# A change to a kernel

A Trainium2 kernel in raw Bass. Each change is traced through the code before it is run; then its result is given, and at the end why.

## The inputs

From the reference program:

~~~python
kernel_name = 'mk_perceiver_d1_seqx_r4_7b1e54'
~~~

The reference program's inputs, by name, type and shape:

~~~text
x: float32 [32, 32, 256]
ctx_1024: float32 [32, 257, 256]
mask_1x1xSxS2_ik1: int32 [1, 1, 32, 257]
L0_xattn_Wq: float32 [256, 256]
L0_xattn_bq: float32 [256]
L0_xattn_Wk: float32 [256, 256]
L0_xattn_bk: float32 [256]
L0_xattn_Wv: float32 [256, 256]
L0_xattn_bv: float32 [256]
L0_xattn_Wo: float32 [256, 256]
L0_xattn_bo: float32 [256]
L0_attn_W_Q: float32 [256, 256]
L0_attn_W_K: float32 [256, 256]
L0_attn_W_V: float32 [256, 256]
L0_attn_W_O: float32 [256, 256]
L0_ffn_router_w: float32 [256, 8]
L0_ffn_w0_kernel: float32 [8, 256, 1368]
L0_ffn_w1_kernel: float32 [8, 256, 1368]
L0_ffn_wo_kernel: float32 [8, 1368, 256]
~~~

## The kernel

This version passes the check below. Parts that the changes do not touch are left out, as marked.

~~~python
from contextlib import ExitStack
import concourse.bass as bass
from concourse import mybir
F32 = mybir.dt.float32
F32R = mybir.dt.float32r
I32 = mybir.dt.int32
ALU = mybir.AluOpType
ACT = mybir.ActivationFunctionType
X = mybir.AxisListType.X
P = 128
B, S, D = 32, 32, 256
SC = 257
NH, DH = 16, 16
KH = D // P
BT = P // S
TT = B // BT
HG = P // S
G = NH // HG
E, CAP = 8, 32
HF = 1368
HT = -(-HF // P)
SL = TT * CAP
WF = 3
SP_ = SL // P
EPS = 1e-5
RW, RH = 4, 3
EQ = 4
NT = EQ * HT
MASKED = -1e20
NC_ = 128 + 128 + 16 + 8 + 8 + 32 + 4 + 8 + 8 + 256
def constants():
    import numpy as np
    p = np.arange(P)
    ident = np.eye(P)
    before = (p[:, None] < p[None, :])
    freq = np.float32(10000.0) ** (np.float32(-2.0) * np.arange(DH // 2, dtype=np.float32) / np.float32(DH))
    angle = (p % S).astype(np.float32)[:, None] * freq
    cos, sin = np.cos(angle), np.sin(angle)
    causal = np.where(np.arange(S)[None, :] <= (p % S)[:, None], 0.0, -1e30)
    block = (p % 64)[:, None] // DH == np.arange(HG)
    expert = np.broadcast_to(np.arange(E) - E, (P, E))
    first_slot = np.broadcast_to(CAP * np.arange(E), (P, E))
    slot = np.broadcast_to(np.arange(E * CAP), (P, E * CAP))
    parts = [ident, before, np.repeat(cos, 2, 1), sin, -sin, causal, block, expert, first_slot, slot]
    table = np.concatenate([np.asarray(t, np.float32) for t in parts], 1)
    assert table.shape == (P, NC_)
    return table
def build(nc, x, ctx_in, mask, weights, xbq, xbk, xbv, xbo, router, w0, w1, wo, table, out):
    with ExitStack() as stack:
        program(nc, stack, x, ctx_in, mask, weights, xbq, xbk, xbv, xbo, router, w0, w1, wo, table, out)
def program(nc, stack, x, ctx_in, mask, weights, xbq, xbk, xbv, xbo, router, w0, w1, wo, table, out):
    def sb(name, shape, dt=F32, scope=stack):
        return scope.enter_context(nc.sbuf_tensor(name, shape, dt))
    def f(ap):
        return ap.bitcast(F32)
    tab = sb("tab", [P, NC_])
    at = [0]
    def column(n):
        at[0] += n
        return tab[:, at[0] - n:at[0]]
    ident, before = column(P), column(P)
    cos16, sin8, nsin8 = column(DH), column(DH // 2), column(DH // 2)
    causal, block, expert_no, first_slot, slot_no = column(S), column(HG), column(E), column(E), column(E * CAP)
    ones = sb("ones", [P, P])
    half = sb("half", [P, TT])
    WT_hi = sb("WT_hi", [P, 8, KH, D], F32R)
    WT_lo = sb("WT_lo", [P, 8, KH, D], F32R)
    x_sb = sb("x_sb", [P, TT, D])
    stat_all = sb("stat_all", [P, TT, NH, 2])
    crossed = ExitStack()
    O_all = sb("O_all", [P, TT, D], scope=crossed)
    VL_all = sb("VL_all", [P, TT, D], scope=crossed)
    crossed.close()
    y_hi, y_lo = sb("y_hi", [P, TT, D], F32R), sb("y_lo", [P, TT, D], F32R)
    bias_col = sb("bias_col", [P, 3 * KH])
    bq_col, bk_col, bv_col = (bias_col[:, KH * i:KH * i + KH] for i in range(3))
    bo_row = sb("bo_row", [P, D])
    router_sb = sb("router_sb", [P, KH, E])
    C_all = sb("C_all", [P, TT, E * CAP])
    XT_hi = sb("XT_hi", [P, KH, E, SL], F32R)
    XT_lo = sb("XT_lo", [P, KH, E, SL], F32R)
    early = ExitStack()
    mask_i = sb("mask_i", [P, SC], I32, early)
    mask_add = sb("mask_add", [P, SC], scope=early)
    QT = sb("QT", [P, KH, TT * P], scope=early)
    KLT = sb("KLT", [P, KH, B], scope=early)
    ctx_raw = sb("ctx_raw", [P, 4, KH, D], scope=early)
    prep = ExitStack()
    bias_raw = sb("bias_raw", [3 * KH, P], scope=prep)
    xn = sb("xn", [P, TT, D], scope=prep)
    bn = sb("bn", [P, TT, 6], scope=prep)
    mv = sb("mv", [P, TT, 2], scope=prep)
    rstd = sb("rstd", [P, TT], scope=prep)
    xnT_hi = sb("xnT_hi", [P, KH, TT * P], F32R, prep)
    xnT_lo = sb("xnT_lo", [P, KH, TT * P], F32R, prep)
    last_raw = sb("last_raw", [B, D], scope=prep)
    lastT_hi = sb("lastT_hi", [P, KH, B, S], F32R, prep)
    lastT_lo = sb("lastT_lo", [P, KH, B, S], F32R, prep)
    w_raw = sb("w_raw", [P, 8, KH, D], scope=prep)
    prep.close()
    ctxT_hi = sb("ctxT_hi", [P, 2, KH, 2 * P], F32R, early)
    ctxT_lo = sb("ctxT_lo", [P, 2, KH, 2 * P], F32R, early)
    KT = sb("KT", [P, 2, KH, SC + 1], scope=early)
    V = sb("V", [P, 4, 2, D], scope=early)
    Qb = sb("Qb", [P, 2, KH, HG, S], scope=early)
    Sc = sb("Sc", [P, 2, G, SC + 1], scope=early)
    Pr = sb("Pr", [P, 2, G, SC + 1], scope=early)
    nmax = sb("nmax", [P, 2, G], scope=early)
    PT = sb("PT", [P, 2, 2, G, P], scope=early)
# ... lines 110 to 144 left out
    CT = sb("CT", [P, TT, 2, P])
# ... lines 146 to 149 left out
    Y = sb("Y", [P, TT, 2, D])
    fin = sb("fin", [P, 4, D])
    bank = stack.enter_context(nc.psum_tensor("bank", [P, 8, 512], F32))
    bk = [bank[:, i, :] for i in range(8)]
    names = """const_in x_in bias_in bo_in last_in w_made w_hi w_lo router_in mask_in xbo_done
# ... lines 155 to 163 left out
        r_x_made r_x_kept diag_zero
        split_act split_dve split_pool h_made gelu_done h_done hhi_done hlo_done y_made
        y_read_act y_read_dve ct_made ct_read comb_made fin_done out_done hi2 turns_ve turns_po""".split()
    sm = {n: stack.enter_context(nc.semaphore(n)) for n in names}
    w_in = [stack.enter_context(nc.semaphore(f"w_in{i}")) for i in range(8)]
    ctx_in_sem = [stack.enter_context(nc.semaphore(f"ctx_in{i}")) for i in range(4)]
    CH = [(0, 4), (4, 8), (8, HT)]
    raw_in = [stack.enter_context(nc.semaphore(f"raw_in{i}")) for i in range(len(CH))]
    def width(t):
        return min(P, HF - t * P)
    def product3(pe, dst, a_hi, a_lo, b_hi, b_lo, first, last):
        pe.matmul(dst, a_hi, b_lo, start=first, stop=False)
        pe.matmul(dst, a_lo, b_hi, start=False, stop=False)
        return pe.matmul(dst, a_hi, b_hi, start=False, stop=last)
# ... lines 178 to 180 left out
    def free_slot(eng, n):
        if n >= 8:
            eng.wait_ge(sm["first_act"], n - 7)
            if any(by_dve[:n - 7]):
                eng.wait_ge(sm["first_dve"], sum(by_dve[:n - 7]))
    NS = len(slots)
    RAW_DMAS = [3, 3, 4]
    def split_ready(eng, e, t):
        for c, (t0, t1) in enumerate(CH):
            if t == t0:
                eng.wait_ge(raw_in[c], 16 * RAW_DMAS[c] * (e + 1))
    def exists(n, count):
        return not isinstance(n, int) or 0 <= n < count
    def beyond(n, least):
        return not isinstance(n, int) or n >= least
    def one(n):
        return slice(n, n + 1) if isinstance(n, int) else bass.ds(n, 1)
    def tile_of(array, t):
        return array[:, one(t), :].rearrange("p a n -> p (a n)")
    def halves(ap):
        return ap.rearrange("p (k n) -> p k n", k=KH)
    def front(t):
        return bk[1] if isinstance(t, int) and t == TT - 1 else bk[2]
    def back(t):
        return bk[5] if isinstance(t, int) and t == TT - 1 else bk[6]
    def values_of(t):
        return Vs[:, int(isinstance(t, int) and t == TT - 1)]
    BATCHES = [(0, TT - 2), (TT - 2, TT)]
    def late_weights(j, u):
        return {0: (3, 4), 1: (5, 6), 2: (7,)}.get(u, ()) if isinstance(j, int) and j == 0 else ()
    def pipeline(step):
        def run(eng):
            for j in range(3):
                step(j)
            with eng.Fori(3, TT - 1) as j:
                step(j)
            step(TT - 1)
        return run
    def wait_freed(eng, name, half_, n, ring):
        eng.wait_ge(sm[name], NT * half_ + max(n - ring + 1, 0) + 1)
    def done(half_, n):
        return NT * half_ + n + 2
    block_ = stack.enter_context(nc.Block())
    @block_.sync
    def _(sp):
        def load_weight(i):
            sp.dma_start(w_raw[:, i, :, :], weights[i].rearrange("(o p) n -> p o n", p=P)).then_inc(w_in[i], 16)
        sp.dma_start(tab[:, :], table).then_inc(sm["const_in"], 16)
        for i in range(WF):
            load_weight(i)
        sp.dma_start(last_raw[:, :], ctx_in[:, SC - 1, :]).then_inc(sm["last_in"], 16)
        for i, vec in enumerate((xbq, xbk, xbv)):
            sp.dma_start(bias_raw[KH * i:KH * i + KH, :], vec.rearrange("(k p) -> k p", p=P)).then_inc(sm["bias_in"], 16)
        sp.dma_start(x_sb[:, :, :], x.rearrange("(j b) s d -> (b s) j d", b=BT)).then_inc(sm["x_in"], 16)
        sp.dma_start(bo_row[:, :], xbo.rearrange("(a n) -> a n", a=1).broadcast_to([P, D])).then_inc(sm["bo_in"], 16)
        for h in range(HG):
            sp.dma_start(mask_i[h * S:(h + 1) * S, :], mask[0, 0]).then_inc(sm["mask_in"], 16)
        def load_ctx(j, first):
            for u in range(4):
                b = 4 * j + u
                if not first:
                    sp.wait_ge(sm["ctx_turned"], b - 3)
                src = ctx_in[bass.ds(b, 1), 0:2 * P, :] if not isinstance(b, int) else ctx_in[b:b + 1, 0:2 * P, :]
                sp.dma_start(ctx_raw[:, u, :, :], src.rearrange("a (t p) d -> p (a t) d", p=P)).then_inc(ctx_in_sem[u], 16)
        load_ctx(0, True)
        for i in range(WF, 8):
            load_weight(i)
        sp.dma_start(router_sb[:, :, :], router.rearrange("(k p) e -> p k e", p=P)).then_inc(sm["router_in"], 16)
        with sp.Fori(1, TT) as j:
            load_ctx(j, False)
        def load_expert(e, first):
            for c, (t0, t1) in enumerate(CH):
                if not first:
                    for s in ("split_act", "split_dve", "split_pool"):
                        sp.wait_ge(sm[s], HT * (e - 1) + t1 + 1)
                a, z = t0 * P, min(t1 * P, HF)
                for n, w in enumerate((w0, w1)):
                    src = w[bass.ds(e, 1), :, a:z] if not first else w[e:e + 1, :, a:z]
                    sp.dma_start(raw01[:, n, :, a:z], src.rearrange("a (k p) n -> p (a k) n", p=P)).then_inc(raw_in[c], 16)
                full = z // P * P
                src = wo[bass.ds(e, 1), a:full, :] if not first else wo[e:e + 1, a:full, :]
                sp.dma_start(raw2[:, t0:full // P, :], src.rearrange("a (t p) n -> p (a t) n", p=P)).then_inc(raw_in[c], 16)
                if full < z:
                    src = wo[bass.ds(e, 1), full:z, :] if not first else wo[e:e + 1, full:z, :]
                    sp.dma_start(raw2[0:z - full, HT - 1, :], src.rearrange("a p n -> p (a n)")).then_inc(raw_in[c], 16)
        sp.wait_ge(sm["o_read"], B)
        sp.wait_ge(sm["stats_moved"], B)
        load_expert(0, True)
        with sp.Fori(1, E) as e:
            load_expert(e, False)
        out_v = out.rearrange("(j b) s d -> (b s) j d", b=BT)
        for j in range(TT):
            sp.wait_ge(sm["fin_done"], j + 1)
            sp.dma_start(out_v[:, j, :], fin[:, j % 4, :]).then_inc(sm["out_done"], 16)
        sp.wait_ge(sm["out_done"], 16 * TT)
    @block_.tensor
    def _(pe):
        pe.wait_ge(sm["const_in"], 16)
        for n, (kind, i) in enumerate(slots):
            dst = bk[n % 8]
            free_slot(pe, n)
            if kind == "bias":
                pe.wait_ge(sm["bias_in"], 48)
                last = pe.transpose(dst[:, 0:3 * KH], bias_raw[:, :], ident[0:3 * KH, 0:3 * KH])
            elif kind == "w":
                pe.wait_ge(w_in[i], 16)
                for k in range(KH):
                    for o in range(KH):
                        last = pe.transpose(dst[:, k * D + o * P:k * D + (o + 1) * P],
                                            w_raw[:, i, o, k * P:(k + 1) * P], ident)
            elif kind == "xT":
                pe.wait_ge(sm["ln1_done"], 2 * i + 2)
                for k in range(KH):
                    for j in range(2):
                        last = pe.transpose(dst[:, k * D + j * P:k * D + (j + 1) * P],
                                            xn[:, 2 * i + j, k * P:(k + 1) * P], ident)
            elif kind == "q":
                t, n0 = i // 2, i % 2 * 512
                if i == 0:
                    pe.wait_ge(sm["first_act"], n)
                    pe.wait_ge(sm["first_dve"], sum(by_dve[:n]))
                for k in range(KH):
                    last = product3(pe, dst, WT_hi[:, 0, k, t * P:(t + 1) * P], WT_lo[:, 0, k, t * P:(t + 1) * P],
                                    xnT_hi[:, k, n0:n0 + 512], xnT_lo[:, k, n0:n0 + 512], k == 0, k == KH - 1)
            elif kind == "lastT":
                pe.wait_ge(sm["last_in"], 16)
                for k in range(KH):
                    last = pe.transpose(dst[:, k * B:(k + 1) * B], last_raw[:, k * P:(k + 1) * P], ident[0:B, 0:B])
            elif kind == "kl":
                pe.wait_ge(sm["first_act"], n)
                pe.wait_ge(sm["first_dve"], sum(by_dve[:n]))
                for t in range(KH):
                    for k in range(KH):
                        last = product3(pe, dst[:, t * B:(t + 1) * B], WT_hi[:, 1, k, t * P:(t + 1) * P],
                                        WT_lo[:, 1, k, t * P:(t + 1) * P], lastT_hi[:, k, :, 0], lastT_lo[:, k, :, 0],
# ... lines 316 to 409 left out
        def turn_weight(i):
            pe.wait_ge(w_in[i], 16)
            if i >= WF + 2:
                pe.wait_ge(sm["w_lo"], i - WF - 1)
            for k in range(KH):
                for o in range(KH):
                    last = pe.transpose(bk[(2, 6)[(i - WF) % 2]][:, k * D + o * P:k * D + (o + 1) * P],
                                        w_raw[:, i, o, k * P:(k + 1) * P], ident)
            last.then_inc(sm["w_made"], 1)
# ... lines 419 to 438 left out
        def turn_norm(t):
            if not exists(t, TT):
                return
            pe.wait_ge(sm["b_y"], t + 1)
            for k in range(KH):
                last = pe.transpose(front(t)[:, k * P:(k + 1) * P], y1[:, k * P:(k + 1) * P], ident)
            last.then_inc(sm["b_yT_made"], 1)
# ... lines 446 to 467 left out
        def scores(t, gp, gh):
            if not exists(t, TT):
                return
            if (gp, gh) == (0, 0):
                pe.wait_ge(sm["b_kT"], t + 1)
                pe.wait_ge(sm["b_qT"], t + 1)
            elif (gp, gh) == (1, 0):
                pe.wait_ge(sm["b_s0_made"], t + 1)
            for b in range(BT):
                at_ = ((gp * 2 + gh) * BT + b) * S
                last = pe.matmul(front(t)[:, at_:at_ + S], qTb[64 * gp:64 * gp + 64, gh, b, :, :],
                                 kT[64 * gp:64 * gp + 64, gh, b * S:(b + 1) * S], start=True, stop=True)
            if gh == 1:
                last.then_inc(sm[("b_s0_made", "b_s_made")[gp]], 1)
        def turn_self_probs(t):
            if not exists(t, TT):
                return
            pe.wait_ge(sm["b_exp"], t + 1)
            for g in range(G):
                last = pe.transpose(back(t)[:, g * P:(g + 1) * P], pr2[:, g % 2, g // 2, :, :], ident)
            last.then_inc(sm["b_pT_made"], 1)
        def self_outputs(t, g):
            if not exists(t, TT):
                return
            if g == 0:
                pe.wait_ge(sm["b_pT_act"], t + 1)
                pe.wait_ge(sm["b_pT_dve"], t + 1)
            for h in range(HG):
                c = (g * HG + h) * (DH + 1)
                last = pe.matmul(back(t)[:, c:c + DH + 1], PTd[:, g, h, :, :], values_of(t)[:, g * HG + h, :], start=True, stop=True)
            if g == G - 1:
                last.then_inc(sm["b_o_made"], 1)
        def turn_self(t):
            if not exists(t, TT):
                return
            pe.wait_ge(sm["b_o"], t + 1)
            for k in range(KH):
                last = pe.transpose(back(t)[:, k * P:(k + 1) * P], O2[:, k * P:(k + 1) * P], ident)
            last.then_inc(sm["b_oT_made"], 1)
# ... lines 507 to 515 left out
        def turn_router(t):
            if not exists(t, TT):
                return
            pe.wait_ge(sm["c_y"], t + 1)
            for k in range(KH):
                last = pe.transpose(back(t)[:, k * P:(k + 1) * P], y2[:, k * P:(k + 1) * P], ident)
            last.then_inc(sm["c_yT_made"], 1)
        def logits(t):
            if not exists(t, TT):
                return
            pe.wait_ge(sm["c_yT"], t + 1)
            for k in range(KH):
                last = pe.matmul(back(t)[:, 0:E], yTf[:, k, :], router_sb[:, k, :], start=k == 0, stop=k == KH - 1)
            last.then_inc(sm["c_logits_made"], 1)
# ... lines 530 to 539 left out
                    project_out(j - 3)
                elif u == 2:
                    turn_cross(j - 1)
                elif u == 3:
                    turn_norm(j - 1)
                turn_ctx(b + 2, (u + 2) % 4, 16 * (j + 1 + (u + 2) // 4))
                outputs(b - 2, (u - 2) % 4)
                if u == 0:
                    turn_qk(j - 2)
                elif u == 1:
                    scores(j - 2, 0, 1)
                elif u == 2:
                    turn_self_probs(j - 2)
                energies(b, u, 1)
                if u == 1:
                    logits(j - 3)
                elif u == 2:
                    project_cross(j - 1)
                elif u == 3:
                    project_self(j - 1, False)
                    turn_self(j - 2)
                keys(b + 1, (u + 1) % 4)
                if u == 0:
                    turn_router(j - 3)
                elif u == 1:
                    scores(j - 2, 1, 0)
                elif u == 2:
                    self_outputs(j - 2, 0)
                turn_probs(b - 1, (u - 1) % 4, 0)
                if u == 2:
                    self_outputs(j - 2, 1)
                turn_probs(b - 1, (u - 1) % 4, 1)
                if u == 1:
                    scores(j - 2, 1, 1)
                elif u == 2:
                    self_outputs(j - 2, 2)
                values(b + 1, (u + 1) % 4)
                if u == 0:
                    scores(j - 2, 0, 0)
                elif u == 2:
                    self_outputs(j - 2, 3)
                for i in late_weights(j, u):
                    turn_weight(i)
        pipeline(step)(pe)
        def positions(k):
            t0, t1 = BATCHES[k]
            n = (t1 - t0) * E
            pe.wait_ge(sm["r_chosen"], k + 1)
            pe.matmul(bk[0][:, 0:2 * n], before, chosen[:, :, t0:t1, :], start=True, stop=True)
            pe.matmul(bk[0][:, 2 * n:3 * n], ones[:, :], chosen[:, 0, t0:t1, :], start=True, stop=True)\
              .then_inc(sm["r_pos_made"], 1)
        def dispatch(t):
            pe.wait_ge(sm["c_kept"], t + 1)
            pe.wait_ge(sm["r_disp"], t + 1)
            if t >= 1:
                pe.wait_ge(sm["r_x_kept"], t)
            for i, src in enumerate((y_hi, y_lo)):
                for m in range(KH):
                    last = pe.matmul(bk[3 + i][:, m * D:(m + 1) * D], src[:, t, m * P:(m + 1) * P], disp[:, t % 2, :],
                                     start=True, stop=True)
            last.then_inc(sm["r_x_made"], 1)
        def turn_weights_of(i):
            if i >= 1:
                pe.wait_ge(sm["ct_read"], i)
            for q in range(4):
                t, k = 2 * i + q // 2, q % 2
                last = pe.transpose(bk[7][:, q * P:(q + 1) * P], C_all[:, t, k * P:(k + 1) * P], ident)
            last.then_inc(sm["ct_made"], 1)
        y_, z = TT - 2, TT - 1
        turn_probs(B - 1, (B - 1) % 4, 0)
        project_self(y_, True)
        project_out(y_ - 1)
        turn_probs(B - 1, (B - 1) % 4, 1)
        outputs(B - 2, (B - 2) % 4)
        turn_qk(y_)
        outputs(B - 1, (B - 1) % 4)
        turn_router(y_ - 1)
        scores(y_, 0, 0)
        scores(y_, 0, 1)
        turn_cross(z)
        scores(y_, 1, 0)
        project_cross(z)
        scores(y_, 1, 1)
        logits(y_ - 1)
        turn_norm(z)
        project_self(z, False)
        turn_self_probs(y_)
        project_self(z, True)
        turn_qk(z)
        self_outputs(y_, 0)
        self_outputs(y_, 1)
        scores(z, 0, 0)
        scores(z, 0, 1)
        scores(z, 1, 0)
        positions(0)
        scores(z, 1, 1)
        self_outputs(y_, 2)
        self_outputs(y_, 3)
        turn_self(y_)
        dispatch(0)
        turn_self_probs(z)
        project_out(y_)
        dispatch(1)
        for g in range(G):
            self_outputs(z, g)
        turn_router(y_)
        turn_self(z)
        logits(y_)
        dispatch(2)
        project_out(z)
        dispatch(3)
        turn_router(z)
        logits(z)
        dispatch(4)
        turn_weights_of(0)
        turn_weights_of(1)
        dispatch(5)
        turn_weights_of(2)
        positions(1)
        dispatch(y_)
        dispatch(z)
        turn_weights_of(3)
        pe.wait_ge(sm["r_x_kept"], TT)
        pe.wait_ge(sm["ct_read"], 4)
        def up(half_, n):
            if n >= NT:
                return
            e, t = EQ * half_ + n // HT, n % HT
            w = width(t)
            pe.wait_ge(sm["split_act"], done(half_, n))
            pe.wait_ge(sm["split_dve"], done(half_, n))
            wait_freed(pe, "h_done", half_, n, RH)
            for i in range(2):
                for k in range(KH):
                    last = product3(pe, bk[3 * i + n % RH][0:w, 0:SL], W01_hi[:, n % RW, i, k, 0:w],
                                    W01_lo[:, n % RW, i, k, 0:w], XT_hi[:, k, one(e), :], XT_lo[:, k, one(e), :],
                                    k == 0, k == KH - 1)
            last.then_inc(sm["h_made"], 1)
        def down(half_, n):
            q, t = n // HT, n % HT
            w = width(t)
            pe.wait_ge(sm["hhi_done"], done(half_, n))
            pe.wait_ge(sm["hlo_done"], done(half_, n))
            pe.wait_ge(sm["split_pool"], done(half_, n))
            if t == 0:
                for by in ("y_read_act", "y_read_dve"):
                    pe.wait_ge(sm[by], EQ * half_ + max(q - 1, 0) + 1)
            for h in range(SP_):
                last = product3(pe, bk[6 + q % 2][:, h * D:(h + 1) * D], hid_hi[0:w, n % RW, h * P:(h + 1) * P],
                                hid_lo[0:w, n % RW, h * P:(h + 1) * P], W2_hi[0:w, n % RW, :], W2_lo[0:w, n % RW, :],
                                t == 0 and h == 0, t == HT - 1 and h == SP_ - 1)
            last.then_inc(sm["y_made"], 1)
        pe.sem_inc(sm["h_made"], 1)
        pe.sem_inc(sm["y_made"], 1)
        with pe.Fori(0, E // EQ) as half_:
            up(half_, 0)
            up(half_, 1)
            for n in range(NT):
                up(half_, n + 2)
                down(half_, n)
        pe.wait_ge(sm["y_read_dve"], E + 1)
        pe.wait_ge(sm["y_read_act"], E + 1)
        for t in range(TT):
            for k in range(2):
                last = pe.matmul(bk[t][:, 0:D], CT[:, t, k, :], Y[:, t, k, :], start=k == 0, stop=k == 1)
            last.then_inc(sm["comb_made"], 1)
    @block_.scalar
    def _(ac):
        for n, (kind, i) in enumerate(slots):
            src = bk[n % 8]
            ac.wait_ge(sm["first_made"], n + 1)
            if kind == "bias":
                last = ac.activation(bias_col[:, :], src[:, 0:3 * KH], ACT.Copy)
            elif kind == "w":
                last = ac.activation(WT_hi[:, i, :, :], src.rearrange("p (k n) -> p k n", k=KH), ACT.Copy)
            elif kind == "xT":
                last = ac.activation(xnT_hi[:, :, i * D:(i + 1) * D], src.rearrange("p (k n) -> p k n", k=KH), ACT.Copy)
            elif kind == "q":
                t, n0 = i // 2, i % 2 * 512
                last = ac.activation(QT[:, t, n0:n0 + 512], src, ACT.Identity, bias=bq_col[:, t:t + 1])
            elif kind == "lastT":
                last = ac.activation(lastT_hi[:, :, :, :].rearrange("p k b s -> p (k b) s"),
                                     src[:, 0:KH * B].unsqueeze(2).broadcast_to([P, KH * B, S]), ACT.Copy)
            elif kind == "kl":
                for t in range(KH):
                    last = ac.activation(KLT[:, t, :], src[:, t * B:(t + 1) * B], ACT.Identity, bias=bk_col[:, t:t + 1])
            elif kind == "vl":
                last = ac.activation(VL_all[:, 2 * i:2 * i + 2, :], src.rearrange("p (k n) -> p k n", k=2), ACT.Copy)
            last.then_inc(sm["first_act"], 1)
        def split_weight(i):
            ac.wait_ge(sm["w_made"], i - WF + 1)
            ac.activation(WT_hi[:, i, :, :], halves(bk[(2, 6)[(i - WF) % 2]]), ACT.Copy).then_inc(sm["w_hi"], 1)
        def split_ctx(b, r):
            if not exists(b, B):
                return
            ac.wait_ge(sm["ctx_turned"], b + 1)
            if beyond(b, 2):
                ac.wait_ge(sm["v_made"], b - 1)
            ac.activation(ctxT_hi[:, r % 2, :, :], halves(bk[0]), ACT.Copy).then_inc(sm["ctx_hi"], 1)
# ... lines 739 to 774 left out
        def keep(t, made, dst, src, ready):
            if not exists(t, TT):
                return
            ac.wait_ge(sm[made], t + 1)
            if made == "b_v_made" and beyond(t, 1) and front(t) is bk[2]:
                ac.wait_ge(sm["b_o_made"], t)
            ac.activation(dst, src, ACT.Copy).then_inc(sm[ready], 1)
# ... lines 782 to 788 left out
        def keep_self_values(t):
            keep(t, "b_v_made", values_of(t)[:, :, 0:DH], front(t)[:, 0:D].rearrange("p (h d) -> p h d", d=DH), "b_v")
        def split_norm(t):
            keep(t, "b_yT_made", yT_hi[:, :, :], halves(front(t)[:, 0:D]), "b_yT_hi")
        def keep_self_keys(t):
            keep(t, "b_qkT_made", kT[:, :, :], halves(front(t)[:, D:2 * D]), "b_kT")
        def split_self(t):
            keep(t, "b_oT_made", O2T_hi[:, :, :], halves(back(t)[:, 0:D]), "b_oT_hi")
        def keep_router(t):
            keep(t, "c_yT_made", yTf[:, :, :], halves(back(t)[:, 0:D]), "c_yT")
        def keep_logits(t):
            if exists(t, TT):
                keep(t, "c_logits_made", tile_of(lg, t), back(t)[:, 0:E], "c_lg")
# ... lines 802 to 852 left out
        pipeline(step)(ac)
        def split(half_, n):
            if n >= NT:
                return
            e, t = EQ * half_ + n // HT, n % HT
            w = width(t)
            split_ready(ac, e, t)
            wait_freed(ac, "h_made", half_, n, RW)
            ac.activation(W01_hi[:, n % RW, :, :, 0:w].rearrange("p i k n -> p (i k) n"),
                          raw01[:, :, :, t * P:t * P + w].rearrange("p i k n -> p (i k) n"), ACT.Copy)\
              .then_inc(sm["split_act"], 1)
        def keep_expert(half_, q):
            ac.wait_ge(sm["y_made"], done(half_, HT * q + HT - 1))
            for g in range(2):
                dst = Y[q * CAP:(q + 1) * CAP, g::4, one(half_), :].rearrange("p h a n -> p (h a) n")
                last = ac.activation(dst, halves(bk[6 + q % 2][g * CAP:(g + 1) * CAP, :]), ACT.Copy)
            last.then_inc(sm["y_read_act"], 1)
        ac.sem_inc(sm["split_act"], 1)
        ac.sem_inc(sm["gelu_done"], 1)
        ac.sem_inc(sm["hhi_done"], 1)
        ac.sem_inc(sm["y_read_act"], 1)
        def router_exp(k):
            t0, t1 = BATCHES[k]
            ac.wait_ge(sm["r_shifted"], k + 1)
            ac.activation(eq_[:, t0:t1, :], rest[:, t0:t1, :], ACT.Exp).then_inc(sm["r_exp"], 1)
        def keep_inputs(t):
            ac.wait_ge(sm["r_x_made"], t + 1)
            for i, dst in enumerate((XT_hi, XT_lo)):
                last = ac.activation(dst[:, :, :, t * CAP:(t + 1) * CAP],
                                     bk[3 + i].rearrange("p (k e c) -> p k e c", k=KH, e=E), ACT.Copy)
            last.then_inc(sm["r_x_kept"], 1)
        def keep_weights_of(i):
            ac.wait_ge(sm["ct_made"], i + 1)
            ac.activation(CT[:, 2 * i:2 * i + 2, :, :], bk[7].rearrange("p (t k n) -> p t k n", t=2, k=2), ACT.Copy)\
              .then_inc(sm["ct_read"], 1)
        y_, z = TT - 2, TT - 1
        keep_probs(B - 1, (B - 1) % 4)
        keep_self_values(y_)
        keep_self_keys(y_)
        keep_router(y_ - 1)
        split_cross(z)
        keep_logits(y_ - 1)
        split_norm(z)
        self_exp(y_)
        router_exp(0)
        spread_probs(y_)
        keep_self_values(z)
        keep_self_keys(z)
        self_exp(z)
        split_self(y_)
        keep_inputs(0)
        spread_probs(z)
        keep_inputs(1)
        keep_router(y_)
        split_self(z)
        keep_logits(y_)
        keep_inputs(2)
        keep_inputs(3)
        keep_router(z)
        keep_logits(z)
        keep_inputs(4)
        keep_weights_of(0)
        keep_weights_of(1)
        router_exp(1)
        keep_inputs(5)
        keep_weights_of(2)
        keep_inputs(y_)
        keep_inputs(z)
        keep_weights_of(3)
        with ac.Fori(0, E // EQ) as half_:
            for n in range(3):
                split(half_, n)
            for n in range(NT):
                w = width(n % HT)
                ac.wait_ge(sm["h_made"], done(half_, n))
                wait_freed(ac, "h_done", half_, n, RH)
                ac.activation(act[0:w, n % RH, :], bk[n % RH][0:w, 0:SL], ACT.Gelu_apprx_tanh).then_inc(sm["gelu_done"], 1)
                split(half_, n + 3)
                ac.wait_ge(sm["h_done"], done(half_, n))
                wait_freed(ac, "y_made", half_, n, RW)
                ac.activation(hid_hi[0:w, n % RW, :], hid[0:w, n % RH, :], ACT.Copy).then_inc(sm["hhi_done"], 1)
                if n % HT == 2 and n > HT:
                    keep_expert(half_, n // HT - 1)
            keep_expert(half_, EQ - 1)
    @block_.vector
    def _(ve):
        ve.memset(ones[:, :], 1.0)
        ve.memset(half[:, :], -0.5).then_inc(sm["ones_set"], 1)
        def low(n, kind, i):
            ve.wait_ge(sm["first_act"], n + 1)
            src = bk[n % 8]
            if kind == "w":
                hi, lo = WT_hi[:, i, :, :], WT_lo[:, i, :, :]
            elif kind == "xT":
                hi, lo = xnT_hi[:, :, i * D:(i + 1) * D], xnT_lo[:, :, i * D:(i + 1) * D]
            if kind == "lastT":
                hi, lo = (z[:, :, :, :].rearrange("p k b s -> p (k b) s") for z in (lastT_hi, lastT_lo))
                src = src[:, 0:KH * B].unsqueeze(2).broadcast_to([P, KH * B, S])
            else:
                src = halves(src)
            ve.tensor_tensor(lo, src, f(hi), ALU.subtract).then_inc(sm["first_dve"], 1)
        for n, (kind, i) in enumerate(slots):
            if kind in ("w", "lastT"):
                low(n, kind, i)
        ve.wait_ge(sm["x_in"], 16)
        for j in range(TT):
            ve.bn_stats(bn[:, j, :], x_sb[:, j, :]).then_inc(sm["ln1_stats"], 1)
        ve.wait_ge(sm["ln1_stats"], TT)
        for j in range(TT):
            ve.bn_aggr(mv[:, j, :], bn[:, j, :]).then_inc(sm["ln1_stats"], 1)
        ve.wait_ge(sm["ln1_stats"], 2 * TT)
        ve.tensor_scalar(mv[:, :, 1], mv[:, :, 1], EPS, None, ALU.add).then_inc(sm["ln1_var"], 1)
        ve.wait_ge(sm["ln1_rstd"], 1)
        for j in range(TT):
            ve.tensor_scalar(xn[:, j, :], x_sb[:, j, :], mv[:, j, 0:1], rstd[:, j:j + 1], ALU.subtract, ALU.mult)\
              .then_inc(sm["ln1_done"], 1)
        for n, (kind, i) in enumerate(slots):
            if kind == "xT":
                low(n, kind, i)
        ve.wait_ge(sm["mask_in"], 64)
        ve.tensor_scalar(mask_add[:, :], mask_i[:, :], 0.0, MASKED * 4.0, ALU.is_equal, ALU.mult).then_inc(sm["maskb_set"], 1)
        def split_weight(i):
            ve.wait_ge(sm["w_hi"], i - WF + 1)
            ve.tensor_tensor(WT_lo[:, i, :, :], halves(bk[(2, 6)[(i - WF) % 2]]), f(WT_hi[:, i, :, :]), ALU.subtract)\
              .then_inc(sm["w_lo"], 1)
        def split_ctx(b, r):
            if not exists(b, B):
                return
            ve.wait_ge(sm["ctx_hi"], b + 1)
# ... lines 982 to 985 left out
        def maxima(b, r, pair):
# ... lines 987 to 989 left out
            for q in range(2):
                g = 2 * pair + q
                if beyond(b, 2):
                    ve.wait_ge(sm["p_ready"], 4 * b - 7 + g)
                ve.sem_inc(sm["turns_ve"], 1)
                ve.tensor_tensor_reduce(Sc[:, r % 2, g, 0:SC], bk[3 + q][:, 0:SC], mask_add[:, :], -0.25, 3e38,
                                        ALU.add, ALU.min, nmax[:, r % 2, g:g + 1]).then_inc(sm["s_read"], 1)
        def rows_of(array, b, r):
            t = b // BT if isinstance(b, int) else (b - r) // BT
            return array[r * S:(r + 1) * S, one(t)]
# ... lines 1000 to 1008 left out
        def move_stats(b, r):
            ve.wait_ge(sm["p_ready"], 4 * b + 4)
            rows = rows_of(stat_all, b, r).rearrange("p a h k -> p (a h) k").rearrange("p (g h) k -> p g h k", h=HG)
            for h in range(HG):
                last = ve.tensor_copy(rows[:, :, h, :], Pr[h * S:(h + 1) * S, r % 2, :, SC - 1:SC + 1])
            last.then_inc(sm["stats_moved"], 1)
# ... lines 1015 to 1024 left out
        def invert_sums(t):
# ... lines 1026 to 1028 left out
            if beyond(t, 1):
                ve.wait_ge(sm["a_norm"], t)
            ve.sem_inc(sm["turns_ve"], 1)
            ve.reciprocal(rinv[:, :], stat_all[:, one(t), :, 1].rearrange("p a h -> p (a h)")).then_inc(sm["a_inv"], 1)
        def split_cross(t):
# ... lines 1034 to 1040 left out
        def add_and_norm(t, who, part):
# ... lines 1042 to 1055 left out
            if beyond(t, 1):
                ve.wait_ge(sm[who + "_y"], t)
            ve.sem_inc(sm["turns_ve"], 1)
            ve.bn_stats(ln_bn[who][:, :], tile_of(x_sb, t)).then_inc(sm[who + "_bn"], 1)
            ve.wait_ge(sm[who + "_bn"], t + 1)
            ve.sem_inc(sm["turns_ve"], 1)
            ve.bn_aggr(ln_mv[who][:, :], ln_bn[who][:, :]).then_inc(sm[who + "_mv"], 1)
            ve.wait_ge(sm[who + "_mv"], t + 1)
            ve.tensor_scalar(ln_mv[who][:, 1:2], ln_mv[who][:, 1:2], EPS, None, ALU.add).then_inc(sm[who + "_var"], 1)
        def low_parts(t, hi_done, lo, src, hi, ready):
            if not exists(t, TT):
                return
            ve.wait_ge(sm[hi_done], t + 1)
            ve.tensor_tensor(lo, src, f(hi), ALU.subtract).then_inc(sm[ready], 1)
        def split_norm(t):
            low_parts(t, "b_yT_hi", yT_lo[:, :, :], halves(front(t)[:, 0:D]), yT_hi[:, :, :], "b_yT_lo")
        def split_self(t):
            low_parts(t, "b_oT_hi", O2T_lo[:, :, :], halves(back(t)[:, 0:D]), O2T_hi[:, :, :], "b_oT_lo")
# ... lines 1074 to 1086 left out
        def spread_queries(t):
            if not exists(t, TT):
                return
            ve.wait_ge(sm["b_kT"], t + 1)
            if beyond(t, 1):
                ve.wait_ge(sm["b_s_made"], t)
            ve.tensor_tensor(qTb[:, :, :, :, :].rearrange("p k b h s -> p (k b) h s"),
                             front(t)[:, 0:D].rearrange("p (kb s) -> p kb s", s=S).unsqueeze(2).broadcast_to([P, KH * BT, HG, S]),
                             block.unsqueeze(1).unsqueeze(3).broadcast_to([P, KH * BT, HG, S]), ALU.mult)\
              .then_inc(sm["b_qT"], 1)
        flat = lambda t: t[:, :, :, :, :].rearrange("p a g b s -> p (a g b) s")
        def shift_scores(t):
            if not exists(t, TT):
                return
            ve.wait_ge(sm["b_s_made"], t + 1)
            if beyond(t, 1):
                ve.wait_ge(sm["b_exp"], t)
            ve.scalar_tensor_tensor(out=flat(sc2), in0=front(t).rearrange("p (q s) -> p q s", s=S), scalar=0.25,
                                    in1=causal.unsqueeze(1).broadcast_to([P, NH, S]), op0=ALU.mult, op1=ALU.add)\
              .then_inc(sm["b_scaled"], 1)
            ve.wait_ge(sm["b_scaled"], t + 1)
            ve.tensor_reduce(mx2[:, :], flat(sc2), X, ALU.max).then_inc(sm["b_max"], 1)
            ve.wait_ge(sm["b_max"], t + 1)
            ve.tensor_tensor(flat(sc2), flat(sc2), mx2[:, :].unsqueeze(2).broadcast_to([P, NH, S]), ALU.subtract)\
              .then_inc(sm["b_shift"], 1)
        def normalise(t):
            if not exists(t, TT):
                return
            ve.wait_ge(sm["b_o_made"], t + 1)
            sums = back(t)[:, 0:NH * (DH + 1)].rearrange("p (h d) -> p h d", d=DH + 1)
            ve.reciprocal(inv2[:, :], sums[:, :, DH]).then_inc(sm["b_inv"], 1)
            ve.wait_ge(sm["b_inv"], t + 1)
            ve.tensor_tensor(O2[:, :].rearrange("p (h d) -> p h d", d=DH), sums[:, :, 0:DH],
                             inv2[:, :].unsqueeze(2).broadcast_to([P, NH, DH]), ALU.mult).then_inc(sm["b_o"], 1)
# ... lines 1121 to 1134 left out
        def step(j):
            for u in range(4):
# ... lines 1137 to 1161 left out
                if u == 1:
                    shift_scores(j - 2)
                elif u == 2:
                    add_and_norm(j - 1, "b", 1)
# ... lines 1166 to 1170 left out
        def chain(ins):
            ins.then_inc(sm["r_dve"], 1)
            count[0] += 1
            ve.wait_ge(sm["r_dve"], count[0])
        def batch(k):
            t = slice(*BATCHES[k])
            n = t.stop - t.start
            return t, n, (lambda a: a[:, t].unsqueeze(2).broadcast_to([P, n, E])), \
                (lambda a: a.unsqueeze(1).broadcast_to([P, n, E]))
        def shift_logits(k):
            t, n, per_expert, _ = batch(k)
            ve.wait_ge(sm["c_lg"], t.stop)
            chain(ve.tensor_reduce(rmax[:, t], lg[:, t, :], X, ALU.max))
            ve.tensor_tensor(rest[:, t, :], lg[:, t, :], per_expert(rmax), ALU.subtract).then_inc(sm["r_shifted"], 1)
        def gates_of(k):
            t, n, per_expert, _ = batch(k)
            ve.wait_ge(sm["r_exp"], k + 1)
            chain(ve.tensor_reduce(rsum[:, t], eq_[:, t, :], X, ALU.add))
            chain(ve.reciprocal(rinv_[:, t], rsum[:, t]))
            chain(ve.tensor_tensor(gates[:, t, :], eq_[:, t, :], per_expert(rinv_), ALU.mult))
        def choose(k, c):
            t, n, per_expert, per_tile = batch(k)
            src = (gates, rest)[c]
            chain(ve.tensor_reduce(gate[:, c, t], src[:, t, :], X, ALU.max))
            chain(ve.tensor_tensor(eq_[:, t, :], src[:, t, :], per_expert(gate[:, c, :]), ALU.is_equal))
            chain(ve.tensor_tensor(pick[:, t, :], eq_[:, t, :], per_tile(expert_no), ALU.mult))
            chain(ve.tensor_reduce(lowest[:, t], pick[:, t, :], X, ALU.min))
            chain(ve.tensor_tensor(chosen[:, c, t, :], per_tile(expert_no), per_expert(lowest), ALU.is_equal))
            if c == 0:
                chain(ve.tensor_tensor(weighted[:, t, :], chosen[:, 0, t, :], gates[:, t, :], ALU.mult))
                chain(ve.tensor_tensor(rest[:, t, :], gates[:, t, :], weighted[:, t, :], ALU.subtract))
            else:
                ve.sem_inc(sm["r_chosen"], 1)
        def slots_of(k):
            t, n, _, _ = batch(k)
            ve.wait_ge(sm["r_pos_made"], k + 1)
            bank_pos = bk[0][:, 0:3 * n * E].rearrange("p (w t e) -> p w t e", w=3, t=n)
            chain(ve.tensor_scalar(counted[:, t, :], bank_pos[:, 2], float(CAP), None, ALU.min))
            ve.tensor_copy(pos[:, 0, t, :], bank_pos[:, 0])
            chain(ve.tensor_tensor(pos[:, 1, t, :], bank_pos[:, 1], counted[:, t, :], ALU.add))
            chain(ve.tensor_scalar(over[:, :, t, :], pos[:, :, t, :], float(CAP), 1e4, ALU.is_ge, ALU.mult))
            chain(ve.tensor_tensor(over[:, :, t, :], over[:, :, t, :], pos[:, :, t, :], ALU.add))
            chain(ve.tensor_tensor(over[:, :, t, :], over[:, :, t, :],
                                   first_slot.unsqueeze(1).unsqueeze(1).broadcast_to([P, 2, n, E]), ALU.add))
            chain(ve.tensor_tensor(over[:, :, t, :], over[:, :, t, :], chosen[:, :, t, :], ALU.mult))
            chain(ve.tensor_reduce(slot_of[:, :, t], over[:, :, t, :], X, ALU.add))
        def weigh(t):
            ve.tensor_scalar(C_all[:, t, :], slot_no, slot_of[:, 0, t:t + 1], gate[:, 0, t:t + 1], ALU.is_equal, ALU.mult)
            if t >= 2:
                ve.wait_ge(sm["r_both"], t - 1)
            ve.tensor_scalar(second[:, t % 2, :], slot_no, slot_of[:, 1, t:t + 1], gate[:, 1, t:t + 1],
                             ALU.is_equal, ALU.mult).then_inc(sm["r_first"], 1)
        def tokens_of(t):
            ve.wait_ge(sm["r_both"], t + 1)
            if t >= 2:
                ve.wait_ge(sm["r_x_made"], t - 1)
            ve.tensor_scalar(disp[:, t % 2, :], C_all[:, t, :], 0.0, None, ALU.not_equal).then_inc(sm["r_disp"], 1)
        y_, z = TT - 2, TT - 1
        keep_probs(B - 1, (B - 1) % 4, 0)
        add_and_norm(y_ - 1, "c", 0)
        keep_probs(B - 1, (B - 1) % 4, 1)
        keep_outputs(B - 2, (B - 2) % 4)
        add_and_norm(y_ - 1, "c", 1)
        invert_sums(z)
        spread_queries(y_)
        keep_outputs(B - 1, (B - 1) % 4)
        split_cross(z)
        add_and_norm(z, "b", 0)
        add_and_norm(z, "b", 1)
        split_norm(z)
        shift_scores(y_)
        rotate(z)
        shift_logits(0)
        spread_probs(y_)
        gates_of(0)
        choose(0, 0)
        spread_queries(z)
        choose(0, 1)
        slots_of(0)
        weigh(0)
        weigh(1)
        shift_scores(z)
        tokens_of(0)
        normalise(y_)
        split_self(y_)
        tokens_of(1)
        spread_probs(z)
        weigh(2)
        add_and_norm(y_, "c", 0)
        add_and_norm(y_, "c", 1)
        tokens_of(2)
        weigh(3)
        tokens_of(3)
        weigh(4)
        normalise(z)
        split_self(z)
        add_and_norm(z, "c", 0)
        tokens_of(4)
        add_and_norm(z, "c", 1)
        weigh(5)
        tokens_of(5)
        shift_logits(1)
        gates_of(1)
        choose(1, 0)
        choose(1, 1)
        slots_of(1)
        weigh(y_)
        weigh(z)
        tokens_of(y_)
        tokens_of(z)
        def split(half_, n):
            if n >= NT:
                return
            e, t = EQ * half_ + n // HT, n % HT
            w = width(t)
            split_ready(ve, e, t)
            ve.wait_ge(sm["split_act"], done(half_, n))
            wait_freed(ve, "h_made", half_, n, RW)
            ve.tensor_tensor(W01_lo[:, n % RW, :, :, 0:w].rearrange("p i k n -> p (i k) n"),
                             raw01[:, :, :, t * P:t * P + w].rearrange("p i k n -> p (i k) n"),
                             f(W01_hi[:, n % RW, :, :, 0:w]).rearrange("p i k n -> p (i k) n"), ALU.subtract)\
              .then_inc(sm["split_dve"], 1)
        def keep_expert(half_, q):
            ve.wait_ge(sm["y_made"], done(half_, HT * q + HT - 1))
            for g in range(2, 4):
                dst = Y[q * CAP:(q + 1) * CAP, g::4, one(half_), :].rearrange("p h a n -> p (h a) n")
                last = ve.tensor_copy(dst, halves(bk[6 + q % 2][g * CAP:(g + 1) * CAP, :]))
            last.then_inc(sm["y_read_dve"], 1)
        ve.sem_inc(sm["split_dve"], 1)
        ve.sem_inc(sm["h_done"], 1)
        ve.sem_inc(sm["hlo_done"], 1)
        ve.sem_inc(sm["y_read_dve"], 1)
        with ve.Fori(0, E // EQ) as half_:
            for n in range(3):
                split(half_, n)
            for n in range(NT):
                w = width(n % HT)
                ve.wait_ge(sm["gelu_done"], done(half_, n))
                wait_freed(ve, "hhi_done", half_, n, RH)
                wait_freed(ve, "hlo_done", half_, n, RH)
                ve.tensor_tensor(hid[0:w, n % RH, :], bk[3 + n % RH][0:w, 0:SL], act[0:w, n % RH, :], ALU.mult)\
                  .then_inc(sm["h_done"], 1)
                split(half_, n + 3)
                ve.wait_ge(sm["hhi_done"], done(half_, n))
                wait_freed(ve, "y_made", half_, n, RW)
                ve.tensor_tensor(hid_lo[0:w, n % RW, :], hid[0:w, n % RH, :], f(hid_hi[0:w, n % RW, :]), ALU.subtract)\
                  .then_inc(sm["hlo_done"], 1)
                if n % HT == 2 and n > HT:
                    keep_expert(half_, n // HT - 1)
            keep_expert(half_, EQ - 1)
        for j in range(TT):
            ve.wait_ge(sm["comb_made"], j + 1)
            if j >= 4:
                ve.wait_ge(sm["out_done"], 16 * 4)
            ve.tensor_tensor(fin[:, j % 4, :], bk[j][:, 0:D], x_sb[:, j, :], ALU.add).then_inc(sm["fin_done"], 1)
    @block_.gpsimd
    def _(po):
        po.wait_ge(sm["ones_set"], 1)
        po.wait_ge(sm["ln1_var"], 1)
        po.tensor_tensor(rstd[:, :], mv[:, :, 1], half[:, :], ALU.pow).then_inc(sm["ln1_rstd"], 1)
        po.wait_ge(sm["const_in"], 16)
        po.wait_ge(sm["bo_in"], 16)
        po.wait_ge(sm["ln1_done"], TT)
        for j in range(TT):
            po.tensor_tensor(x_sb[:, j, :], x_sb[:, j, :], bo_row[:, :], ALU.add).then_inc(sm["xbo_done"], 1)
        po.wait_ge(sm["first_act"], NS)
        po.wait_ge(sm["first_dve"], sum(by_dve))
        def spread(b, r):
            if not exists(b, B):
                return
            if beyond(b, 2):
                po.wait_ge(sm["s_made"], 2 * b - 2)
            for_b = slice(b * S, (b + 1) * S) if isinstance(b, int) else bass.ds(b * S, S)
            po.tensor_tensor(Qb[:, r % 2, :, :, :], QT[:, :, for_b].unsqueeze(2).broadcast_to([P, KH, HG, S]),
                             block.unsqueeze(1).unsqueeze(3).broadcast_to([P, KH, HG, S]), ALU.mult)\
              .then_inc(sm["qb_ready"], 1)
            po.tensor_copy(KT[:, r % 2, :, 2 * P:SC], KLT[:, :, one(b)]).then_inc(sm["kl_ready"], 1)
        def by_head(ap):
            return ap.rearrange("p (h d) -> p h d", d=DH)
        def finish_cross(t):
            if not exists(t, TT):
                return
            if beyond(t, 1):
                po.wait_ge(sm["a_oT_made"], t)
            po.wait_ge(sm["a_inv"], t + 1)
            prob = stat_all[:, one(t), :, 0].rearrange("p a h -> p (a h)")
            po.tensor_tensor(by_head(Ot[:, :]), by_head(tile_of(VL_all, t)), prob.unsqueeze(2).broadcast_to([P, NH, DH]),
                             ALU.mult).then_inc(sm["a_last"], 1)
            po.wait_ge(sm["o_read"], BT * t + BT)
            po.wait_ge(sm["a_last"], t + 1)
            po.tensor_tensor(Ot[:, :], Ot[:, :], tile_of(O_all, t), ALU.add).then_inc(sm["a_add"], 1)
            po.wait_ge(sm["a_add"], t + 1)
            po.tensor_tensor(by_head(Ot[:, :]), by_head(Ot[:, :]), rinv[:, :].unsqueeze(2).broadcast_to([P, NH, DH]),
                             ALU.mult).then_inc(sm["a_norm"], 1)
        def rotate(t):
            if not exists(t, TT):
                return
            po.wait_ge(sm["b_cos"], t + 1)
            po.wait_ge(sm["b_sin"], t + 1)
            po.tensor_tensor(qk[:, :], qk[:, :], qk_s[:, :, :].rearrange("p h d -> p (h d)"), ALU.add).then_inc(sm["b_rope"], 1)
        def power(t, who):
            if not exists(t, TT):
                return
            po.wait_ge(sm[who + "_var"], t + 1)
            po.tensor_tensor(ln_r[who][:, :], ln_mv[who][:, 1:2], half[:, 0:1], ALU.pow).then_inc(sm[who + "_r"], 1)
        def keep_normed(t):
            if not exists(t, TT):
                return
            po.wait_ge(sm["c_y"], t + 1)
            po.sem_inc(sm["turns_po"], 1)
            po.tensor_copy(tile_of(y_hi, t), y2[:, :]).then_inc(sm["c_rounded"], 1)
            po.wait_ge(sm["c_rounded"], t + 1)
# ... lines 1383 to 1402 left out
        def add_choices(t):
            po.wait_ge(sm["r_first"], t + 1)
            po.tensor_tensor(C_all[:, t, :], C_all[:, t, :], second[:, t % 2, :], ALU.add).then_inc(sm["r_both"], 1)
# ... lines 1406 to 1423 left out
        po.wait_ge(sm["r_x_kept"], TT)
        po.sem_inc(sm["split_pool"], 1)
        with po.Fori(0, E // EQ) as half_:
            for n in range(NT):
                e, t = EQ * half_ + n // HT, n % HT
                w = width(t)
                split_ready(po, e, t)
                wait_freed(po, "y_made", half_, n, RW)
                po.sem_inc(sm["turns_po"], 1)
                po.tensor_copy(W2_hi[0:w, n % RW, :], raw2[0:w, t, :]).then_inc(sm["hi2"], 1)
                po.wait_ge(sm["hi2"], NT * half_ + n + 1)
                po.tensor_tensor(W2_lo[0:w, n % RW, :], raw2[0:w, t, :], f(W2_hi[0:w, n % RW, :]), ALU.subtract)\
                  .then_inc(sm["split_pool"], 1)
_SQUARE = ["L0_xattn_Wq", "L0_xattn_Wk", "L0_xattn_Wv", "L0_xattn_Wo", "L0_attn_W_Q", "L0_attn_W_K", "L0_attn_W_V",
           "L0_attn_W_O"]
_INS = ["x", "ctx_1024", "mask_1x1xSxS2_ik1", *_SQUARE, "L0_xattn_bq", "L0_xattn_bk", "L0_xattn_bv", "L0_xattn_bo",
        "L0_ffn_router_w", "L0_ffn_w0_kernel", "L0_ffn_w1_kernel", "L0_ffn_wo_kernel"]
def make(nc, arrays):
    ap = {n: nc.dram_tensor(f"in_{n}", a.shape, mybir.dt.from_np(a.dtype), kind="ExternalInput").ap()
          for n, a in arrays.items()}
    out = nc.dram_tensor("out", (B, S, D), F32, kind="ExternalOutput").ap()
    build(nc, ap["x"], ap["ctx_1024"], ap["mask_1x1xSxS2_ik1"], [ap[n] for n in _SQUARE], ap["L0_xattn_bq"],
          ap["L0_xattn_bk"], ap["L0_xattn_bv"], ap["L0_xattn_bo"], ap["L0_ffn_router_w"], ap["L0_ffn_w0_kernel"],
          ap["L0_ffn_w1_kernel"], ap["L0_ffn_wo_kernel"], ap["table"], out)
# ... lines 1448 to 1458 left out
~~~

## The check

Each version is built for the chip and then run in the instruction-level simulator with its race detector on. The run must end, and the outputs must be finite and agree with the reference within bounds. A version can fail by a data race, a semaphore race, a deadlock, NaN or inf, wrong values, a read of memory that it has not written, or a refusal by the build. The simulator fills memory that was never written with NaN and refuses most reads of bytes that still belong to an earlier tile.

## Change 1, to the kernel above

~~~diff
--- before.py
+++ after.py
@@ -62,6 +62,7 @@
     cos16, sin8, nsin8 = column(DH), column(DH // 2), column(DH // 2)
     causal, block, expert_no, first_slot, slot_no = column(S), column(HG), column(E), column(E), column(E * CAP)
     ones = sb("ones", [P, P])
+    gelu_first = sb("gelu_first", [P, 1])
     half = sb("half", [P, TT])
     WT_hi = sb("WT_hi", [P, 8, KH, D], F32R)
     WT_lo = sb("WT_lo", [P, 8, KH, D], F32R)
@@ -629,9 +630,9 @@
         self_outputs(y_, 0)
         self_outputs(y_, 1)
         scores(z, 0, 0)
+        positions(0)
         scores(z, 0, 1)
         scores(z, 1, 0)
-        positions(0)
         scores(z, 1, 1)
         self_outputs(y_, 2)
         self_outputs(y_, 3)
@@ -914,14 +915,15 @@
         keep_weights_of(0)
         keep_weights_of(1)
         router_exp(1)
+        ac.activation(gelu_first[:, :], half[:, 0:1], ACT.Gelu_apprx_tanh)
+        for n in range(3):
+            split(0, n)
         keep_inputs(5)
         keep_weights_of(2)
         keep_inputs(y_)
         keep_inputs(z)
         keep_weights_of(3)
         with ac.Fori(0, E // EQ) as half_:
-            for n in range(3):
-                split(half_, n)
             for n in range(NT):
                 w = width(n % HT)
                 ac.wait_ge(sm["h_made"], done(half_, n))
@@ -933,6 +935,9 @@
                 ac.activation(hid_hi[0:w, n % RW, :], hid[0:w, n % RH, :], ACT.Copy).then_inc(sm["hhi_done"], 1)
                 if n % HT == 2 and n > HT:
                     keep_expert(half_, n // HT - 1)
+            with ac.Fori(half_, E // EQ - 1):
+                for n in range(3):
+                    split(half_ + 1, n)
             keep_expert(half_, EQ - 1)
     @block_.vector
     def _(ve):
@@ -1247,9 +1252,9 @@
         spread_queries(z)
         choose(0, 1)
         slots_of(0)
+        shift_scores(z)
         weigh(0)
         weigh(1)
-        shift_scores(z)
         tokens_of(0)
         normalise(y_)
         split_self(y_)
@@ -1300,9 +1305,9 @@
         ve.sem_inc(sm["h_done"], 1)
         ve.sem_inc(sm["hlo_done"], 1)
         ve.sem_inc(sm["y_read_dve"], 1)
+        for n in range(3):
+            split(0, n)
         with ve.Fori(0, E // EQ) as half_:
-            for n in range(3):
-                split(half_, n)
             for n in range(NT):
                 w = width(n % HT)
                 ve.wait_ge(sm["gelu_done"], done(half_, n))
@@ -1317,6 +1322,9 @@
                   .then_inc(sm["hlo_done"], 1)
                 if n % HT == 2 and n > HT:
                     keep_expert(half_, n // HT - 1)
+            with ve.Fori(half_, E // EQ - 1):
+                for n in range(3):
+                    split(half_ + 1, n)
             keep_expert(half_, EQ - 1)
         for j in range(TT):
             ve.wait_ge(sm["comb_made"], j + 1)
~~~

### Trace

1. The hunks, in order.
 - `gelu_first = sb("gelu_first", [P, 1])`: new SBUF buffer, 4 bytes per partition, F32.
 - Tensor queue: `positions(0)` goes from after `scores(z, 1, 0)` to before `scores(z, 0, 1)`. Touches bk[0], `r_chosen`, `r_pos_made`, and bk[1] through its neighbours.
 - Scalar queue: after `router_exp(1)`, a new Gelu activation from `half` into `gelu_first`, then `split(0, n)` for n = 0, 1, 2, all before `keep_inputs(5)`. Touches `raw01`, `W01_hi`, `raw_in`, `h_made`, `split_act`. The three splits at the loop head go.
 - Scalar loop tail: `with ac.Fori(half_, E // EQ - 1)` runs `split(half_ + 1, n)` before the last `keep_expert`.
 - Vector queue: `shift_scores(z)` goes ahead of `weigh(0)` and `weigh(1)`. Touches `sc2`, `mx2`, bk[1], `b_scaled`, `b_max`, `b_shift`.
 - Vector queue: `split(0, n)` goes from the loop head to before the loop, and the same inner loop is added at its tail. Touches `W01_lo`, `split_dve`.

2. `gelu_first`. Its only access is the write `ac.activation(gelu_first[:, :], half[:, 0:1], ACT.Gelu_apprx_tanh)`. Nothing reads it. The source `half` is written by `ve.memset(half[:, :], -0.5).then_inc(sm["ones_set"], 1)`. Is that write ordered before the scalar read? Scalar has by then waited in `router_exp(1)` for `r_shifted` >= 2, whose increment is on the vector queue. Before it, vector's `low` waits and the chain `ln1_var` -> gpsimd `ones_set` wait -> `ln1_rstd` -> vector's `ve.wait_ge(sm["ln1_rstd"], 1)` put the memset's completion before `r_shifted`. The operand is SBUF to SBUF, F32, one column, which is legal for this engine. Closed.

3. `positions(0)` earlier. It waits `r_chosen` >= 1, which vector increments at the end of `choose(0, 1)`. Does vector need `scores(z, 0, 1)` or later before that? Vector order is `shift_scores(y_)`, `rotate(z)`, `shift_logits(0)`, `spread_probs(y_)`, `gates_of(0)`, `choose(0, 0)`, `spread_queries(z)`, `choose(0, 1)`. `spread_queries(z)` waits `b_kT` >= 8 from scalar's `keep_self_keys(z)`, fed by `turn_qk(z)`, which tensor issues earlier, and `b_s_made` >= 7, from `scores(y_, 1, 1)`, also earlier. `gates_of(0)` needs `r_exp` >= 1 from `router_exp(0)`, before `keep_self_values(z)` on scalar. So no wait on the moved scores. `spread_probs` and `rotate` bodies are left out in part; their callers keep their places. The bank is bk[0], while the surrounding scores write `front(z)` = bk[1], so the banks differ. Closed.

4. `shift_scores(z)` earlier. It waits `b_s_made` >= 8, from `scores(z, 1, 1)`. Tensor reaches it after `positions(0)`, `scores(z, 0, 1)`, `scores(z, 1, 0)`; the last two wait on nothing that `weigh` produces (`b_s0_made` at most). `positions(0)` is satisfied before `slots_of(0)` finishes. It also waits `b_exp` >= 7, from `self_exp(y_)`, before `router_exp(0)` on scalar, so `sc2` is free if `b_exp` marks the read of `sc2`. `weigh(0)` and `weigh(1)` use `slot_of`, `gate`, `C_all`, `second`, none of which `shift_scores` touches; `slots_of(0)` ends in `chain(...)`, so `slot_of` is finished. Tensor's `dispatch(0)` waits `r_disp` >= 1, after `tokens_of(0)`, which still follows `weigh(0)`. Closed.

5. Scalar `split(0, n)`. The helper reads `split_ready(ac, e, t)` then `wait_freed(ac, "h_made", half_, n, RW)`.
 - n = 0: e = 0, t = 0, c = 0, so it waits `raw_in[0]` >= 16 * 3 * 1 = 48. Sync loads chunk 0 once `o_read` and `stats_moved` reach B, which the pipeline supplies, so this passes.
 - Then `eng.wait_ge(sm[name], NT * half_ + max(n - ring + 1, 0) + 1)` = 0 + max(0 - 4 + 1, 0) + 1 = 1. So scalar needs `h_made` >= 1.
 - n = 1 and n = 2 give 1 as well.

6. Question: who raises `h_made` to 1? The printed increments are two. `last.then_inc(sm["h_made"], 1)` sits in `up`, called only in the expert loop. `pe.sem_inc(sm["h_made"], 1)` is the seed, and stands on the tensor queue below the waits
 `pe.wait_ge(sm["r_x_kept"], TT)` and `pe.wait_ge(sm["ct_read"], 4)`.
 The diff does not move it. So the seed needs `r_x_kept` = 8 and `ct_read` = 4.

7. Question: can those counts be met while scalar stands in `split(0, 0)`? `r_x_kept` is incremented only by `keep_inputs`. Before the split, scalar has issued `keep_inputs(0)` to `keep_inputs(4)`, so the count reaches 5. `keep_inputs(5)`, `(6)`, `(7)` are printed after the split. `ct_read` comes from `keep_weights_of(0)` and `(1)`, so 2; the remaining two also follow.

8. Running tensor from there: `dispatch(5)` waits `r_x_kept` >= 5, met, and raises `r_x_made` to 6. `turn_weights_of(2)` waits `ct_read` >= 2, met. `positions(1)` waits `r_chosen` >= 2, which vector gives after `router_exp(1)`, already issued. `dispatch(y_)` with t = 6 waits `r_x_kept` >= 6. That needs `keep_inputs(5)`, which is behind scalar's wait for `h_made` >= 1, whose seed is behind this very wait on tensor. The two queues hold each other.

9. Could the seed overtake the wait? `sem_inc` is a sequencer instruction following a `wait_ge` on one instruction stream. The Trainium skill describes an engine wait as taking place in that engine's own stream, and limits the tensor queue's reordering to LDWEIGHTS pulled ahead, so the seed does not pass an unmet wait. Another engine seeding `h_made` is not printed: scalar seeds `split_act`, `gelu_done`, `hhi_done`, `y_read_act`; vector seeds `split_dve`, `h_done`, `hlo_done`, `y_read_dve`; gpsimd seeds `split_pool`.

10. The remaining queues. Vector stops in its own `split(0, 0)` or earlier: it waits `split_act` >= done(0, 0) = 2, while scalar has only the seed 1. `tokens_of(z)` waits `r_x_made` >= 6, which is met. Gpsimd stops at `po.wait_ge(sm["r_x_kept"], TT)`. Sync waits for `split_act` in `load_expert(1)`. None frees the pair.

11. The inner loops `ac.Fori(half_, E // EQ - 1)` with bounds 0..1 and 1..1 run once and then not at all, so expert index `half_ + 1` is at most 1. Whether a loop starting at a register value is accepted is a builder matter that the Trainium skill does not settle. The SBUF growth is small, 4 bytes before padding, and the total cannot be formed from the printed lines.

12. Weighing: the reorderings of `positions(0)` and `shift_scores(z)` close. The hoisted scalar split meets an unmet `h_made` >= 1 on every schedule, in a cycle with tensor's `r_x_kept` >= 6. No race is found on the way there. A build refusal of the nested loop is possible but unsupported. The forecast is a hang.

Verdict before the run: it deadlocks (chance of passing: 3 in 100).

### Result

The version deadlocked.

~~~text
DeadlockException: Deadlock detected!
simulate(): machine quiescent with 24 timeline(s) still parked — deadlock:
  core 0 I-146: parked on SemWait { wait: SyncWait { sync_type: semaphore, id: 205, ant_name: Some("split_act"), wait_mode: sem_ge_reg, wait_value: None, wait_reg: Some("SP_tmp_142") }, receive_overhead_ns: 0 }
  core 0 I-2347: parked on SemWait { wait: SyncWait { sync_type: semaphore, id: 203, ant_name: Some("r_x_kept"), wait_mode: sem_ge_imm, wait_value: Some(6), wait_reg: None }, receive_overhead_ns: 29 }
  core 0 I-4368: parked on SemWait { wait: SyncWait { sync_type: semaphore, id: 208, ant_name: Some("h_made"), wait_mode: sem_ge_imm, wait_value: Some(1), wait_reg: None }, receive_overhead_ns: 8 }
[cut]
~~~

## Trying a fix

Steps 5 to 9 found this fault. I-4368 waits for `h_made` >= 1 in scalar's `split(0, 0)`; I-2347 is tensor's `dispatch(y_)`, waiting for `r_x_kept` >= 6. The seed must precede `dispatch(y_)`; before `positions(1)` it also keeps the hoisted splits early. The message is cut after three entries.

~~~diff
--- before.py
+++ after.py
@@ -657,4 +657,5 @@
         dispatch(5)
         turn_weights_of(2)
+        pe.sem_inc(sm["h_made"], 1)
         positions(1)
         dispatch(y_)
@@ -691,5 +692,4 @@
                                 t == 0 and h == 0, t == HT - 1 and h == SP_ - 1)
             last.then_inc(sm["y_made"], 1)
-        pe.sem_inc(sm["h_made"], 1)
         pe.sem_inc(sm["y_made"], 1)
         with pe.Fori(0, E // EQ) as half_:
~~~

Of `r_x_kept` and `ct_read`, the seed needs only `r_x_kept` >= 5 and `ct_read` >= 2, both reached before scalar's split, so the cycle opens. The total of `h_made` stays the same, and later increments follow the seed on one queue. `up` still stands below `r_x_kept` >= 8 and `ct_read` >= 4. The risk is the left-out placement of `W01_hi` and `W01_lo`: if they share bytes with routing buffers, the earlier writes may race. Chance of passing: 77 in 100.

The patched version deadlocked.

~~~text
DeadlockException: Deadlock detected!
simulate(): machine quiescent with 5 timeline(s) still parked — deadlock:
  The program has branches, so an instruction said to be still to come may never run.
  Core 0: DVE is stuck at I-7875 (FusedRegOps, just before kernel.py:1294): raw_in0 (Sem236) is 384 and must be >= 432. Everything found on this core that adds to it has run; SP I-153 (DMACopy, kernel.py:263) is the last in program order.
  Core 0: ACT is stuck at I-7814 (FusedRegOps, just before kernel.py:862): raw_in0 (Sem236) is 384 and must be >= 432. Everything found on this core that adds to it has run; SP I-153 (DMACopy, kernel.py:263) is the last in program order.
[cut]
~~~

### A second try, on top of the first

The first cause held: the cycle over `h_made` is gone, and a second fault that it hid now shows. DVE and ACT both want `raw_in0` >= 432 while it stays at 384; the message is cut after them. `split_ready` asks 16 * 3 * (e + 1): the eight experts give 384, and 432 means e = 8. With `EQ` = 4 that is `split(half_ + 1, 0)` at `half_` = 1. So the body of `ac.Fori(half_, E // EQ - 1)`, and its vector twin, was entered although its bounds were 1 and 1; step 11 took it as empty. Likely this loop form runs its body before any test. One repair is to leave that tail out of the last half. The two halves can be unrolled on both queues, with the tail chosen at build time.

~~~diff
--- before.py
+++ after.py
@@ -924,5 +924,5 @@
         keep_inputs(z)
         keep_weights_of(3)
-        with ac.Fori(0, E // EQ) as half_:
+        for half_ in range(E // EQ):
             for n in range(NT):
                 w = width(n % HT)
@@ -936,5 +936,5 @@
                 if n % HT == 2 and n > HT:
                     keep_expert(half_, n // HT - 1)
-            with ac.Fori(half_, E // EQ - 1):
+            if half_ + 1 < E // EQ:
                 for n in range(3):
                     split(half_ + 1, n)
@@ -1308,5 +1308,5 @@
         for n in range(3):
             split(0, n)
-        with ve.Fori(0, E // EQ) as half_:
+        for half_ in range(E // EQ):
             for n in range(NT):
                 w = width(n % HT)
@@ -1323,5 +1323,5 @@
                 if n % HT == 2 and n > HT:
                     keep_expert(half_, n // HT - 1)
-            with ve.Fori(half_, E // EQ - 1):
+            if half_ + 1 < E // EQ:
                 for n in range(3):
                     split(half_ + 1, n)
~~~

With integer halves the tail is built only for `half_` = 0, so the highest expert split is 7 and its wait is 384, which sync supplies. `one`, `done` and `wait_freed` all take integers, and the semaphore totals per half do not change. Both queues held the last run's surplus tail only at the end, so most of the expert work had already passed. The scalar and vector programs grow; a late race or a size limit remains possible. Chance of passing: 88 in 100.

The patched version passed the check.

The pass bears out both causes: seed order and the surplus tail at `half_` = 1. It does not explain why the equal-bounds body ran; "runs its body before any test" remains a guess. The patched version was not run on a chip. The patch cures both faults and keeps the early splits, but gives up the rolled expert loops on the scalar and vector queues. No run tested `gelu_first` or the two reorderings alone. The other printed `Fori` calls have non-empty bounds.

## Why change 1 failed

The rule for the first fault comes from the code: an increment behind a wait on one queue does not fire until that wait is met, so two queues hang when each waits for an increment that stands behind the other's wait. Before the change, the first expert split followed the last `keep_inputs` and `keep_weights_of` on the scalar queue, so nothing that the seed needed stood behind a wait for the seed.

The rule for the second is that a wait above the total of all increments can never be met. An inner loop over an empty range is no safe guard when its start is the outer loop's register: the run shows its body entered in the last half. Before the change, the splits stood at the head of each half, so they covered only the halves that exist. A condition on Python integers leaves the surplus tail out of the program.

A chip would hang on the first cycle too; the Trainium skill's page on debugging hangs names unsatisfiable semaphore waits as a cause. Neither fault was run on a chip.

The trace in hindsight. Steps 5 to 8 decided the first fault, and their counts hold.

Step 11 is false twice. It says "expert index `half_ + 1` is at most 1", but `half_ + 1` is the half, and `e = EQ * half_ + n // HT` gives expert 4 for half 1. It also says that the inner loops "run once and then not at all"; the second run shows that the body was entered at `half_` = 1 as well. The misread index hid what such an entry would ask for: expert 8, which is never loaded.

The builder accepted the nested loop, so step 11's doubt about a refusal is settled, and step 12's forecast of a hang was right with one of the two faults named. Steps 3 and 4 lean on partly left-out bodies such as `spread_probs`, `rotate` and `self_exp`; the patched version keeps both reorderings and passes.

To carry over. When work is hoisted earlier on one engine's queue, find the increment that satisfies each of its waits, and check whether that increment, a seed included, sits behind a wait fed by work now placed after the hoisted lines. When work for the next iteration moves to a loop's tail, check what the last iteration would ask for, and do not trust an empty register-bounded loop to skip it.
